# A change to a kernel

A Trainium2 kernel in raw Bass. Each change is traced through the code before it is run; then its result is given, and at the end why.

## The inputs

The reference program's inputs, by name, type and shape:

~~~text
L0_attn_x: float32 [8, 256, 128]
L0_attn_Wq: float32 [1024, 128]
L0_attn_Wk: float32 [1024, 128]
L0_attn_Wv: float32 [2048, 128]
L0_attn_Wb: float32 [16, 128]
L0_attn_Wa: float32 [16, 128]
L0_attn_A_log: float32 [16]
L0_attn_dt_bias: float32 [16]
L0_attn_Wo: float32 [128, 2048]
L0_attn_conv_q: float32 [1024, 4]
L0_attn_conv_k: float32 [1024, 4]
L0_attn_conv_v: float32 [2048, 4]
L0_ffn_weight: float32 [128, 128]
L1_attn_wq: float32 [128, 128]
L1_attn_wk: float32 [32, 128]
L1_attn_wv: float32 [32, 128]
L1_attn_wo: float32 [128, 128]
L1_ffn_Wr: float32 [8, 128]
L1_ffn_Wg: float32 [8, 512, 128]
L1_ffn_Wu: float32 [8, 512, 128]
L1_ffn_Wd: float32 [8, 128, 512]
~~~

## The kernel

This version passes the check below. Parts that the changes do not touch are left out, as marked.

~~~python
import concourse.bass as bass
from concourse import mybir
from contextlib import ExitStack
F32 = mybir.dt.float32
BF16 = mybir.dt.bfloat16
U32 = mybir.dt.uint32
ALU = mybir.AluOpType
ACT = mybir.ActivationFunctionType
AX = mybir.AxisListType
NB, T, D = 8, 256, 128
H, DK, DV = 16, 64, 128
NE, DFF = 8, 512
NP = NB // 2
NT = 16
GH = 2
NG = H // GH
NJ = GH * 4
NN = NP * NG
RK = 10
LAG = 9
# ... lines 21 to 27 stand in the diff
def program(nc, x_d, wqkv_d, conv_d, wab_d, gate_d, wo_d, sgn_d, lay2_d, wex_d,
            ident_d, bmask_d, emask_d, lmask_d, sel_d, reset_d, out_d):
    with ExitStack() as ctx:
        def sb(name, shape, dt=F32):
            return ctx.enter_context(nc.sbuf_tensor(name, shape, dt))
        def sem(name):
            return ctx.enter_context(nc.semaphore(name))
        D2 = [ctx.enter_context(nc.psum_tensor(f"pair{i}", [128, 1024], F32)) for i in range(2)]
        bank = [D2[i // 2][:, 512 * (i % 2):512 * (i % 2) + 512] for i in range(4)]
        bank += [ctx.enter_context(nc.psum_tensor(f"bank{i}", [128, 512], F32)) for i in range(4, 8)]
        X = sb("X", [128, NT, 128])
        ident = sb("ident", [128, 128])
# ... lines 40 to 62 left out
        YF = sb("YF", [128, NJ, 128])
        YP = sb("YP", [128, NJ, 64])
        XP = sb("XP", [128, NJ, 64])
        SU = sb("SU", [128, 512])
        su2 = SU[:, :].rearrange("p (r x t) -> p r x t", r=16, x=2)
        sub, tmp = su2[:, :, 0, :], su2[:, :, 1, :]
        diag = SU[:, 0:496:33]
# ... lines 70 to 74 left out
        idle = sb("idle", [128, 512], BF16)
        ones = sb("ones", [128, 32])
        spare = sb("spare", [128, 2])
        ST = sb("ST", [128, 8, 32])
# ... lines 79 to 96 stand in the diff
        RR = sb("RR", [128, 2, 4, GH])
# ... lines 98 to 105 stand in the diff
        tri = kyf[:, 520:584].rearrange("p (a b) -> p a b", a=8)
        first, full, order = kyf[:, 584:592], kyf[:, 592:600], kyf[:, 600:600 + NS]
        lane0 = kyf[:, 623:624]
# ... lines 109 to 111 left out
        PT = [[KQf[:, 4096 + 1024 * u:5120 + 1024 * u] for u in range(6)],
              [WQ[:, 1024 * u:1024 * u + 1024] for u in range(4)] + [AMf[:, 6144 + 1024 * u:7168 + 1024 * u] for u in range(2)]]
# ... lines 114 to 116 left out
        ONESM = flat(conv[:, :, :]).rearrange("p (m e) -> p m e", m=4)
        Qy, Q1, Q2 = kcf[:, 0:512], kcf[:, 512:768].bitcast(BF16), kcf[:, 768:1024].bitcast(BF16)
        Q3 = kyf[:, 624:880].bitcast(BF16)
        Ky = [KQf[0:32, 4096:4608]] + [vyf[0:32, 0:512]] * 3
        K1 = [a.bitcast(BF16) for a in [KQf[0:32, 4608:4864]] + [vyf[0:32, 512:768]] * 3]
        K2, K3 = emask[0:32, 0:256].bitcast(BF16), idle[0:32, 0:512]
        MX = [SM[:, 5632 + 32 * i:5664 + 32 * i].rearrange("p (x c g m) -> p x c g m", x=2, c=2, g=2) for i in range(2)]
        MY = [SM[:, 5696 + 16 * i:5712 + 16 * i] for i in range(2)]
        MXP = [[SM[:, o:o + 24].bitcast(BF16).rearrange("p (c k) -> p c k", c=2) for o in (5728 + 48 * i, 5752 + 48 * i)] for i in range(2)]
# ... lines 126 to 138 stand in the diff
        Ab = XPf[:, 384:416].bitcast(BF16).rearrange("p (t e) -> p t e", t=8)
        S1, W12 = XPf[:, 416:424], [XPf[:, 424 + 16 * i:440 + 16 * i].rearrange("p (k t) -> p k t", k=2) for i in range(2)]
# ... lines 141 to 143 left out
        CM2 = PPf[:, 72:256].rearrange("p (i e) -> p i e", i=NS)
        EID = PPf[:, 256:256 + NS]
        POS = [PPf[:, 280 + 16 * i:296 + 16 * i].bitcast(U32).rearrange("p (k t) -> p k t", k=2) for i in range(2)]
        IW = [PPf[:, 312 + NS * i:312 + NS * i + NS].bitcast(U32) for i in range(2)]
        (l_x, l_id, l_wq, l_cv, l_wab, l_gate, l_mask, l_wo) = (
            sem(f"l_{n}") for n in ("x", "id", "wq", "cv", "wab", "gate", "mask", "wo"))
        l_aw, l_zero, l_rep = sem("l_aw"), sem("l_zero"), [sem(f"l_rep{q}") for q in range(NP)]
        s_out = sem("s_out")
        s_set, s_zero, s_gexp = sem("s_set"), sem("s_zero"), sem("s_gexp")
        s_nst, s_nvar, s_nrs, s_nxn, s_ntr, s_nxT = (
            sem(f"s_n{n}") for n in ("st", "var", "rs", "xn", "tr", "xT"))
        s_kproj, s_kcopy, s_ktap, s_kfin, s_ksq, s_ksel = (
            sem(f"s_k{n}") for n in ("proj", "copy", "tap", "fin", "sq", "sel"))
        s_kconv, s_vconv = [sem("s_kconv0"), sem("s_kconv1")], [sem("s_vconv0"), sem("s_vconv1")]
        s_vproj, s_vcopy, s_vtap, s_vfin, s_vtr, s_vV = (
            sem(f"s_v{n}") for n in ("proj", "copy", "tap", "fin", "tr", "V"))
        s_gab, s_gd, s_ga, s_gn, s_gl, s_gs = (sem(f"s_g{n}") for n in ("ab", "d", "a", "n", "l", "s"))
        s_mk, s_gk, s_exp, s_am = (sem(f"s_{n}") for n in ("mk", "gk", "exp", "am"))
        s_fr, s_fw, s_gw, s_kt, s_nq, s_qp, s_qn = (sem(f"s_{n}") for n in ("fr", "fw", "gw", "kt", "nq", "qp", "qn"))
        s_fb, s_fd = [sem("s_fb0"), sem("s_fb1")], [sem(f"s_fd{i}") for i in range(3)]
        s_bi, s_su, s_i0, s_iy, s_ix, s_ia, s_ip, s_ib, s_ic, s_in, s_id, s_yfd, s_yfo, s_yfc = (
            sem(f"s_{n}") for n in ("bi", "su", "i0", "iy", "ix", "ia", "ip", "ib", "ic", "in", "id", "yfd", "yfo", "yfc"))
        s_bo = [sem(f"s_bo{a}") for a in range(4)]
        s_u1p, s_u1, s_v2p, s_v2, s_u2p, s_u2 = (sem(f"s_{n}") for n in ("u1p", "u1", "v2p", "v2", "u2p", "u2"))
        s_o, s_ot, s_ms, s_mt, s_r1, s_r2, s_wo, s_x = (
            sem(f"s_{n}") for n in ("o", "ot", "ms", "mt", "r1", "r2", "wo", "x"))
        s_sgn, s_sgp, s_sgx = sem("s_sgn"), sem("s_sgp"), sem("s_sgx")
        s_one = sem("s_one")
        s_pp, s_p1, s_py, s_p2, s_p3, s_vz = (sem(f"s_{n}") for n in ("pp", "p1", "py", "p2", "p3", "vz"))
        s_un, s_em = [sem("s_un0"), sem("s_un1")], [sem("s_em0"), sem("s_em1")]
        s_tp, s_cm, s_ct, s_cq, l_mx, s_sm, s_dc, s_eo, s_xa = (
            sem(n) for n in ("s_tp", "s_cm", "s_ct", "s_cq", "l_mx", "s_sm", "s_dc", "s_eo", "s_xa"))
# ... lines 176 to 182 stand in the diff
        def squares_of(t):
            return (et, vc)[t // 2 % 2][:, t % 2, :] if t < NK0 else kc[:, t % 2, :]
        def ky_of(t):
            return (ky, vy)[t // 2 % 2 if t < NK0 else 0][:, t % 2]
        def kc_of(t):
            return (kc, qb)[t // 2 % 2 if t < NK0 else 0][:, t % 2, :]
# ... lines 189 to 227 left out
        TB = (53, 76)
        TILE = [TB[i // NS] + i % NS for i in range(NTL)]
# ... lines 230 to 237 left out
        def at_tick(t, *items):
            SIDE.setdefault(t, []).extend(items)
# ... lines 240 to 260 left out
        for q, b, per in ((1, 2, 6), (2, 11, 3), (3, 27, 3)):
            for i in range(len(REP)):
                at_tick(b + i // per, ("rep", q, i))
        for p in range(NP):
            b = 12 * p + 23
            at_tick(b, ("stats", ("ex", p)))
            at_tick(b + 1, ("scale", ("ex", p)))
            at_tick(b + 2, ("norm", ("ex", p)))
            at_tick(b + 3, ("router", p))
        for S in range(2):
# ... lines 271 to 273 left out
            at_tick(b + 2, ("route", S, 2))
            at_tick(b + 3, ("route", S, 3))
# ... lines 276 to 284 stand in the diff
            at_tick(TILE[i], ("G", i))
        for i in range(NTL):
            at_tick(TILE[i] + 1, ("Y", i))
# ... lines 288 to 299 stand in the diff
            items = []
            for ch in range(2):
# ... lines 302 to 312 left out
            return items + SIDE.get(t, [])
# ... lines 314 to 356 left out
        NS_SET = 8
# ... lines 358 to 361 left out
        def _(e):
            e.dma_start(X[:, :, :], x_d.rearrange("b (c p) d -> p (b c) d", p=128)).then_inc(l_x, 16)
            e.dma_start(ident[:, :], ident_d).then_inc(l_id, 16)
# ... lines 365 to 386 left out
            def exponents(n):
# ... lines 388 to 391 left out
                for i in range(3):
# ... lines 393 to 404 left out
                    e.dma_start(ER[q % 5].rearrange("p (x t) -> p x t", t=w),
                                rows.unsqueeze(0).to_broadcast([128, 512 // w, w])).then_inc(s_fd[i], 16)
            def spread(n):
# ... lines 408 to 412 left out
                for hh in range(GH):
                    e.dma_start(FB[64 * hh:64 * hh + 64, sl, :],
                                fscr[p % 2, GH * g + hh:GH * g + hh + 1, :].to_broadcast([64, 512])).then_inc(s_fb[sl], 16)
            def blocks(n):
# ... lines 417 to 424 left out
                for a in range(4):
                    e.wait_ge(s_bo[a], 16 * n + 16)
                    rows = scratch[a].rearrange("(m c) r t -> m c (r t)", c=3)
                    for h in range(2):
                        e.dma_start(SU[32 * a + 8 * h:32 * a + 8 * h + 8, 0:496], rows[:, 0:2, 528 * h:528 * h + 496]).then_inc(s_bi, 16)
# ... lines 430 to 441 stand in the diff
                    if q == 0:
                        e.wait_ge(s_fw, 16 * NP)
                        e.wait_ge(s_gw, 16 * NP)
                        e.wait_ge(s_qp, NP)
                        e.wait_ge(s_one, 1)
                    elif q == 1:
                        e.wait_ge(s_am, 6 * NN)
                        e.wait_ge(s_gk, 3 * NN)
                        e.wait_ge(s_one, 3)
# ... lines 451 to 461 left out
            def item(kind, *a):
# ... lines 463 to 470 left out
                elif kind == "load":
                    i, = a
# ... lines 473 to 478 stand in the diff
                    e.dma_start(XSR[i % NX], xs_d[i // NS][128 * (i % NS):128 * (i % NS) + 128, :]).then_inc(l_xs[i % NX], 16)
                elif kind == "wgt":
                    i, = a
                    e.wait_ge(s_ix2, 2 * (i // NS) + 2)
                    if i >= 6:
                        e.wait_ge(s_y, i - 5)
                    else:
                        e.wait_ge(s_x, 8 * NN)
# ... lines 487 to 496 stand in the diff
                    e.dma_start(out_d[t // 2, (t % 2) * 128:(t % 2) * 128 + 128, :], X[:, t, :]).then_inc(s_out, 16)
            factors(0)
# ... lines 499 to 520 left out
        def _(e):
            def norm(key, b, sm, value):
                i = NI[key]
                e.wait_ge(s_nxn, i + 1)
                if sm is None:
                    second_bank(value)
                elif i != 1:
                    e.wait_ge(sm, value)
# ... lines 529 to 535 stand in the diff
                p = gap(s, "gates")
                if p is not None:
                    e.wait_ge(s_gd, 7 * p + 2)
                key = gap(s, "norm")
                if key is not None:
                    e.wait_ge(s_nxT, NI[key] + 1)
# ... lines 542 to 641 left out
            def half(a, lv, odd):
# ... lines 643 to 723 left out
            def out(n, hh):
# ... lines 725 to 734 left out
                for bt in range(2):
                    e.matmul(b[:, bt * 256:bt * 256 + 256], U[:, hh, 2 * bt, :], AM[:, hh, bt, 512:768],
                             start=True, stop=False, skip_group_check=True)
                    ins = e.matmul(b[:, bt * 256 + 128:bt * 256 + 256], U[:, hh, 2 * bt + 1, :], AM[:, hh, bt, 384:512],
                                   start=False, stop=True, skip_group_check=True)
# ... lines 740 to 746 stand in the diff
                ins.then_inc(s_ms, 1)
            def wout(n, hh):
# ... lines 749 to 779 left out
            for t in range(NK0):
# ... lines 781 to 789 left out
                if t == 2:
                    e.wait_ge(s_set, NS_SET - 1)
                    for o in (0, 32, 64):
                        e.matmul(bank[7][o:o + 32, :], identb[:, 0:32], idle[:, :], start=True, stop=True)
                    e.matmul(bank[4][:, :], identb[:, :], idle[:, :], start=True, stop=True)
# ... lines 795 to 801 left out
            def prep(kind, q):
                b = bank[bank_of((kind, q))]
# ... lines 804 to 810 stand in the diff
                    e.matmul(b[0:32, :], awk, x, start=True, stop=True).then_inc(s_pp, 1)
                else:
# ... lines 813 to 863 left out
            def values(kind, ch, q, c):
                if kind == "pv" and c == 0:
                    if q == 0 and ch == 0:
                        e.wait_ge(s_yfo, NN)
                        e.wait_ge(s_iy, 2 * NN)
                        e.wait_ge(s_one, 3)
# ... lines 870 to 890 left out
            def router(p):
                x = NORMS[NI["ex", p]][4]
# ... lines 893 to 897 left out
            def rank(S):
# ... lines 899 to 902 left out
                for t in range(8):
                    ins = e.matmul(b[:, t + 1:9, :], every, Ab[:, t:t + 1, :].to_broadcast([128, 8 - t, 8]), start=False, stop=t == 7,
                                   skip_group_check=True)
                ins.then_inc(s_rk, 1)
            def expert(kind, i):
                W = WR[i % 6]
# ... lines 909 to 915 stand in the diff
                        e.wait_ge(l_w[i % 6], 16 * (i // 6) + 16)
                    e.wait_ge(*free((kind, i)))
# ... lines 918 to 1012 left out
        def _(e):
            def norm(key):
# ... lines 1015 to 1018 left out
                return e.activation(home[:, 0:w * 128], b[:, 0:w * 128], ACT.Copy).then_inc(s_nxT, 1)
# ... lines 1020 to 1116 left out
            def u1(n):
# ... lines 1118 to 1120 left out
                e.activation(U[:, :, 0:4:2, :], bank[6][:, :].rearrange("p (h b n) -> p h b n", h=GH, b=2), ACT.Copy).then_inc(s_u1, 1)
            def u2(n):
                e.wait_ge(s_u2p, n + 1)
                e.activation(U[:, :, 1:4:2, :], bank[6][:, :].rearrange("p (h b n) -> p h b n", h=GH, b=2), ACT.Copy).then_inc(s_u2, 1)
            def ot(n, hh):
# ... lines 1126 to 1129 left out
                e.activation(OT(n)[:, hh, :], obank(n, hh)[:, :], ACT.Copy).then_inc(s_ot, 1)
            norm(("l0", 0))
            e.wait_ge(s_set, NS_SET - 1)
# ... lines 1133 to 1160 left out
            def item(kind, *a):
                if kind == "Q":
# ... lines 1163 to 1168 left out
                    e.activation(Q1, bank[bank_of((kind, q))][:, :], ACT.Copy).then_inc(s_p1, 1)
                elif kind == "QQ":
                    q, = a
                    e.wait_ge(s_py, 2 * q + 1)
                    e.activation(Q2, Qy, ACT.Copy).then_inc(s_p2, 1)
                elif kind == "K":
# ... lines 1175 to 1181 left out
                    e.activation(K1[q], bank[bank_of((kind, q))][0:32, :], ACT.Copy).then_inc(s_p1, 1)
                elif kind == "KK":
                    q, = a
                    e.wait_ge(s_py, 2 * q + 2)
                    e.activation(K2, Ky[q], ACT.Copy).then_inc(s_p2, 1)
                elif kind == "V":
                    q, = a
                    e.wait_ge(s_pp, 3 * q + 3)
                    e.wait_ge(s_one, 3 if q else 1)
# ... lines 1191 to 1197 left out
                elif kind == "turn":
# ... lines 1199 to 1202 left out
                    e.activation(MXT[ch][x], bank[7][0:24, 0:256], ACT.Copy).then_inc(s_cq, 1)
# ... lines 1204 to 1215 left out
                elif kind == "T":
                    i, = a
                    e.wait_ge(s_et, i + 1)
                    if i >= 2:
                        e.wait_ge(s_u, i - 1)
                    e.activation(XST[i % 2], bank[7][:, 0:128], ACT.Copy).then_inc(s_xt, 1)
# ... lines 1222 to 1225 left out
                        e.wait_ge(s_h, i - 1)
                    e.activation(RG[i % 2], bank[4][:, :], ACT.Relu).then_inc(s_rg, 1)
# ... lines 1228 to 1236 stand in the diff
                        item(*it)
            for s in range(LAG, NN + LAG + 3):
# ... lines 1239 to 1290 left out
        def _(e):
            def norm(key, part=0):
# ... lines 1293 to 1296 left out
                elif key[0] == "sg":
                    e.wait_ge(s_x, 8 * NG * (key[1] + 1))
                elif key[0] == "at":
                    e.wait_ge(s_sgx, key[1] + 1)
                elif key[0] == "ex":
                    e.wait_ge(s_xa, 2 * key[1] + 2)
                s = st[:, i % 2, :]
                st6, mv, rs = (s[:, o:o + k * 4].rearrange("p (k w) -> p k w", k=4) for o, k in ((0, 6), (24, 2), (32, 2)))
                if part < 2:
                    for k in range(w):
                        ins = e.bn_stats(st6[:, k, :], X[:, t0 + k, :])
# ... lines 1308 to 1315 left out
                e.tensor_scalar(rs[:, 0:w, 0], mv[:, 0:w, 1], 1e-5, None, ALU.add).then_inc(s_nvar, 1)
            def norm2(key):
                i = NI[key]
                _, _, t0, w, _ = NORMS[i]
                s = st[:, i % 2, :]
                mv, rs = (s[:, o:o + k * 4].rearrange("p (k w) -> p k w", k=4) for o, k in ((24, 2), (32, 2)))
                e.wait_ge(s_nrs, i + 1)
# ... lines 1323 to 1329 stand in the diff
                return kc_of(t).rearrange("p (b t) -> p b t", b=2)
            def v2(v):
                return vc[:, v % 2, :].rearrange("p (b t) -> p b t", b=2)
            def tap(c, y, ct, s_c, m, k):
                if k:
                    e.wait_ge(s_c, 3 * m + k)
                e.scalar_tensor_tensor(c, y[:, :, k:k + 256], conv[:, ct, k:k + 1], c, ALU.mult, ALU.add).then_inc(s_c, 1)
# ... lines 1337 to 1347 left out
            def gates1(p):
                e.wait_ge(s_gab, 2 * p + 2)
                b = bank[2]
                e.tensor_scalar(gx, b[0:80, :], gate[:, 1:2], None, ALU.add).then_inc(s_gd, 1)
                e.tensor_copy(gB, b[96:112, :]).then_inc(s_gd, 1)
            def gates2(p, k):
                d = 7 * p
                if k == 0:
                    e.wait_ge(s_ga, 6 * p + 6)
                    e.scalar_tensor_tensor(gl, gx, 0.0, gl, ALU.max, ALU.add).then_inc(s_gd, 1)
                elif k == 1:
                    e.wait_ge(s_gd, d + 3)
                    e.tensor_scalar(gl, gl, gate[:, 5:6], None, ALU.mult).then_inc(s_gd, 1)
                elif k == 2:
                    e.scalar_tensor_tensor(gE, gB, 0.0, gE, ALU.min, ALU.subtract).then_inc(s_gd, 1)
                elif k == 3:
                    e.wait_ge(s_gd, d + 4)
                    e.tensor_tensor_scan(gc, reset, gl, 0.0, ALU.mult, ALU.add).then_inc(s_gd, 1)
                else:
                    e.wait_ge(s_gd, d + 6)
                    e.tensor_scalar(gc[32:48, :], gE, 0.6931471805599453, None, ALU.add).then_inc(s_gd, 1)
            def lengths1(p):
# ... lines 1370 to 1374 left out
                e.tensor_scalar(nq, bank[7][64:80, :], 1e-12, 1e-6, ALU.max, ALU.mult).then_inc(s_nq, 1)
# ... lines 1376 to 1381 left out
            def lengths2(p):
                e.wait_ge(s_gl, p + 1)
                e.wait_ge(s_gd, 7 * p + 7)
                e.scalar_tensor_tensor(gn, gn, gate[:, 3:4], gc, ALU.mult, ALU.add).then_inc(s_gs, 1)
# ... lines 1386 to 1403 left out
            def inv_turn(n):
# ... lines 1405 to 1407 left out
                e.transpose(flat(PP[:, :, :]).rearrange("p (t m) -> p t m", t=16),
                            sub.rearrange("p r t -> p t r").unsqueeze(2).to_broadcast([128, 16, 2, 16])).then_inc(s_i0, 1)
            def inv_y0(n):
                e.wait_ge(s_i0, 3 * n + 1)
                e.tensor_tensor(Y0[:, :, :].rearrange("p j (c t) -> p j c t", c=2),
                                flat(PP[:, :, :]).rearrange("p (t m) -> p t m", t=16)[:, :, 0:16].rearrange("p t (c j) -> p j c t", c=2),
                                mask16.rearrange("p (c t) -> p c t", c=2).unsqueeze(1).to_broadcast([128, NJ, 2, 16]), ALU.mult).then_inc(s_i0, 1)
# ... lines 1415 to 1417 left out
            def inv_p0(n):
                e.wait_ge(s_ia, 2 * n + 1)
                e.tensor_scalar(PP0[:, :, 0:16], bank[4][:, 0:128].rearrange("p (j t) -> p j t", t=16), odd16, None, ALU.mult).then_inc(s_ip, 1)
# ... lines 1421 to 1424 left out
            def inv_w0(n):
# ... lines 1426 to 1429 left out
                e.tensor_tensor(YP[:, :, :].rearrange("p j (y t) -> p j y t", y=2), Y0[:, :, :].unsqueeze(2).to_broadcast([128, NJ, 2, 32]),
                                mask32.rearrange("p (y t) -> p y t", y=2).unsqueeze(1).to_broadcast([128, NJ, 2, 32]), ALU.mult).then_inc(s_i0, 1)
# ... lines 1432 to 1508 left out
            def top(ch, q, x):
# ... lines 1510 to 1516 left out
                e.scalar_tensor_tensor(my, mx, -1.0, part(0), ALU.mult, ALU.subtract).then_inc(s_tp, 1)
# ... lines 1518 to 1521 left out
            def route(S, k):
# ... lines 1523 to 1530 left out
                if k == 0:
                    e.wait_ge(s_lg, 2 * S + 2)
                    e.wait_ge(s_rd, then(e.tensor_reduce(S1, LG, AX.X, ALU.max)))
                    then(e.tensor_tensor(LG, LG, wide8(S1), ALU.subtract))
                elif k == 1:
                    e.wait_ge(s_re, S + 1)
                    e.wait_ge(s_rd, then(e.tensor_reduce(S1, SC, AX.X, ALU.add)))
                    e.wait_ge(s_rd, then(e.reciprocal(S1, S1)))
                    e.wait_ge(s_rd, then(e.tensor_tensor(SC, SC, wide8(S1), ALU.mult)))
                    e.wait_ge(s_rd, then(e.tensor_reduce(W12[S][:, 0, :], SC, AX.X, ALU.max)))
                    e.wait_ge(s_rd, then(e.tensor_tensor(EQ, SC, wide8(W12[S][:, 0, :]), ALU.is_equal)))
                elif k == 2:
                    e.wait_ge(s_rd, then(e.tensor_tensor(EQ, EQ, first.unsqueeze(1).to_broadcast([128, 8, 8]), ALU.mult)))
                    e.wait_ge(s_rd, then(e.tensor_reduce(S1, EQ, AX.X, ALU.max)))
                    e.wait_ge(s_rd, then(e.tensor_tensor(O1, EQ, wide8(S1), ALU.is_equal)))
                    e.wait_ge(s_rd, then(e.scalar_tensor_tensor(SC, O1, -2.0, SC, ALU.mult, ALU.add)))
                    e.wait_ge(s_rd, then(e.tensor_reduce(W12[S][:, 1, :], SC, AX.X, ALU.max)))
                elif k == 3:
                    e.wait_ge(s_rd, then(e.tensor_tensor(EQ, SC, wide8(W12[S][:, 1, :]), ALU.is_equal)))
                    e.wait_ge(s_rd, then(e.tensor_tensor(EQ, EQ, first.unsqueeze(1).to_broadcast([128, 8, 8]), ALU.mult)))
                    e.wait_ge(s_rd, then(e.tensor_reduce(S1, EQ, AX.X, ALU.max)))
                    e.wait_ge(s_rd, then(e.tensor_tensor(O2, EQ, wide8(S1), ALU.is_equal)))
                    then(e.tensor_tensor(Ab, O1, O2, ALU.add))
                elif k == 4:
                    e.wait_ge(s_rd, then(e.tensor_tensor(WS, W12[S][:, 0, :], W12[S][:, 1, :], ALU.add)))
                    e.wait_ge(s_rd, then(e.tensor_scalar(WS, WS, 1.1920928955078125e-07, None, ALU.add)))
                    e.wait_ge(s_rd, then(e.reciprocal(WS, WS)))
                    then(e.tensor_tensor(W12[S], W12[S], WS.unsqueeze(1).to_broadcast([128, 2, 8]), ALU.mult))
                elif k == 5:
# ... lines 1560 to 1562 left out
                    e.wait_ge(s_rd, then(e.tensor_tensor(CMP, wide8(RK9[:, 8, :]), full.unsqueeze(1).to_broadcast([128, 8, 8]), ALU.is_gt)))
                    e.wait_ge(s_rd, then(e.tensor_reduce(TL, CMP, AX.X, ALU.add)))
                    e.wait_ge(s_rd, then(e.tensor_tensor(CMP, TL.unsqueeze(1).to_broadcast([128, 8, 8]), tri, ALU.mult)))
                    e.wait_ge(s_rd, then(e.tensor_reduce(START, CMP, AX.X, ALU.add)))
                    then(e.tensor_tensor(END, START, TL, ALU.add))
                elif k == 6:
                    e.wait_ge(s_rd, then(e.scalar_tensor_tensor(RK9[:, 0:8, :], START.unsqueeze(1).to_broadcast([128, 8, 8]), 128.0, RK9[:, 0:8, :],
                                                                ALU.mult, ALU.add)))
                    then(e.tensor_tensor(EQ, RK9[:, 0:8, :], O1, ALU.mult))
                    e.wait_ge(s_rd, then(e.tensor_tensor(CMP, RK9[:, 0:8, :], O2, ALU.mult)))
                    then(e.tensor_reduce(POSf[:, 0, :], EQ, AX.X, ALU.add))
                    e.wait_ge(s_rd, then(e.tensor_reduce(POSf[:, 1, :], CMP, AX.X, ALU.add)))
                    e.tensor_copy(POS[S], POSf).then_inc(s_ix2, 1)
                else:
                    e.wait_ge(s_rd, then(e.tensor_tensor(CM2, END.unsqueeze(1).to_broadcast([128, NS, 8]),
                                                         order.unsqueeze(2).to_broadcast([128, NS, 8]), ALU.is_le)))
                    e.wait_ge(s_rd, then(e.tensor_reduce(EID, CM2, AX.X, ALU.add)))
                    e.wait_ge(s_rd, then(e.tensor_scalar(EID, EID, 7.0, 128.0, ALU.min, ALU.mult)))
                    e.tensor_scalar(IW[S], EID, lane0, None, ALU.add).then_inc(s_ix2, 1)
            def item(kind, *a):
# ... lines 1583 to 1594 left out
                elif kind == "max":
# ... lines 1596 to 1598 left out
                    if u == 0:
                        e.tensor_reduce(MX[ch][:, x, 0, :, :].rearrange("p g m -> p (g m)"), D2[ch][:, :].rearrange("p (a t) -> p a t", a=8),
                                        AX.X, ALU.max).then_inc(s_em[ch], 1)
                    else:
                        e.tensor_reduce(MX[ch][:, x, 1, :, 2 * u - 2:2 * u], D2[ch][:, :].rearrange("p (g m t) -> p g m t", g=2, m=2),
                                        AX.X, ALU.max).then_inc(s_em[ch], 1)
                    if u == 2:
                        top(ch, q, x)
                elif kind == "ctx":
# ... lines 1608 to 1613 left out
                    e.tensor_tensor(CT[ch], bank[5][:, 0:256], RC[ch], ALU.mult).then_inc(s_dc, 1)
                elif kind == "fin":
# ... lines 1616 to 1618 left out
                    e.tensor_tensor(X[:, t:t + 2, :], X[:, t:t + 2, :], bank[5][:, 0:256].rearrange("p (t n) -> p t n", t=2),
                                    ALU.add).then_inc(s_xa, 1)
                elif kind == "stats":
# ... lines 1622 to 1627 stand in the diff
                    p, = a
                    e.wait_ge(s_rp, p + 1)
# ... lines 1630 to 1633 left out
                elif kind == "U":
# ... lines 1635 to 1637 left out
                    if i >= 2:
                        e.wait_ge(s_y, i - 1)
                    e.tensor_tensor(HB[i % 2], bank[6][:, :], RG[i % 2], ALU.mult).then_inc(s_h, 1)
# ... lines 1641 to 1651 stand in the diff
                        item(*it)
            for s in range(LAG, NN + LAG + 3):
                g, i, j, w = s - LAG, s - LAG - 1, s - LAG - 2, s - LAG - 3
# ... lines 1655 to 1665 left out
                for it in PREP0.get(s - 1, []):
# ... lines 1667 to 1717 left out
        def _(e):
# ... lines 1719 to 1726 left out
            e.wait_ge(s_set, 2)
            norm(("l0", 0))
            e.wait_ge(s_set, NS_SET - 1)
            e.wait_ge(l_mask, 64)
            e.tensor_copy(emaskb[:, :, :], emask[:, :].rearrange("p (k t) -> p k t", k=2)).then_inc(s_zero, 1)
            e.memset(YF[:, :, :], 0.0).then_inc(s_zero, 1)
            e.memset(SU[:, :], 0.0).then_inc(s_zero, 1)
            e.memset(PP0[:, :, :], 0.0).then_inc(s_zero, 1)
            e.wait_ge(s_zero, 4)
            def substitute(n, late):
# ... lines 1737 to 1741 left out
                for k in range(14, 0, -1):
# ... lines 1743 to 1746 left out
                    e.tensor_tensor(tmp[:, 0:k, 0:15 - k], sub[:, 0:k, k:k + 1].to_broadcast([128, k, 15 - k]),
                                    sub[:, k:k + 1, k + 1:16].to_broadcast([128, k, 15 - k]), ALU.mult).then_inc(s_su, 1)
# ... lines 1749 to 1752 left out
            def scaled(n):
# ... lines 1754 to 1757 left out
                e.tensor_tensor(KT2[:, n % 2], KQ[:, n % RK, :, 0, :], FB[:, n % 2, :].rearrange("p (b t) -> p b t", b=2),
                                ALU.mult).then_inc(s_kt, 1)
# ... lines 1760 to 1765 left out
            def item(kind, *a):
# ... lines 1767 to 1772 left out
                elif kind == "KK":
                    q, = a
                    e.wait_ge(s_p2, 2 * q + 2)
                    if q == 0:
                        e.wait_ge(l_zero, 32)
                    e.tensor_tensor(K3, Ky[q], K2, ALU.subtract).then_inc(s_p3, 1)
# ... lines 1779 to 1805 stand in the diff
            for s in range(LAG, NN + LAG + 3):
                g, w = s - LAG, s - LAG - 3
# ... lines 1808 to 1815 left out
                if s == 34:
# ... lines 1817 to 1819 left out
                    e.memset(KQf[:, 2048:4096], 0.0).then_inc(s_one, 1)
                if s == 38: item("QQ", 0)
                if s == 39: item("KK", 0)
                if g == NN:
# ... lines 1824 to 1829 left out
                    e.memset(flat(conv[:, :, :]), 0.0).then_inc(s_one, 1)
                    e.wait_ge(s_one, 2)
                    for m in range(4):
                        ins = e.memset(ONESM[:, m, 8 * m:8 * m + 8], 1.0)
                    ins.then_inc(s_one, 1)
# ... lines 1835 to 1844 left out
def kernel(**inputs):
# ... lines 1846 to 1851 left out
    f4 = np.float32
# ... lines 1853 to 1888 left out
    def packed(a):
        return c((np.asarray(a, f4).view(np.uint32) >> 16).astype(np.uint16)).view(f4)
    full = lambda v: np.broadcast_to(np.asarray(v, f4).reshape(1, -1), (128, np.asarray(v).size))
    arrays["lay2"] = np.concatenate([
        i["L1_attn_wq"].reshape(2, 2, 4, 8, 128).transpose(1, 3, 0, 2, 4).reshape(128, 128).T,
        i["L1_attn_wk"].reshape(2, 2, 8, 128).transpose(1, 2, 0, 3).reshape(32, 128).T,
# ... lines 1895 to 1897 left out
        packed(c(np.where(s < t, f4(-1e30), f4(0)))),
        packed((s < t).astype(f4)),
        packed(np.ones((128, 128), f4)),
        full(e[None, :] < e[:, None]),
        full(8 - e),
# ... lines 1903 to 1908 stand in the diff
        i["L1_ffn_Wu"].transpose(0, 2, 1),
        i["L1_ffn_Wd"].transpose(0, 2, 1).reshape(8, 4, 128, 128).transpose(0, 2, 1, 3).reshape(8, 128, 512),
    ], axis=2).reshape(1024, 1536)
    order = ("x", "wqkv", "conv", "wab", "gate", "wo", "sgn", "lay2", "wex", "ident", "bmask", "emask", "lmask", "sel", "reset")
# ... lines 1913 to 1915 left out
    args = [nc.dram_tensor(k, v.shape, _mybir.dt.from_np(v.dtype), kind="ExternalInput").ap() for k, v in arrays.items()]
    out = nc.dram_tensor("out_0_dram", (NB, T, D), _mybir.dt.float32, kind="ExternalOutput").ap()
    program(nc, *args, out)
    res = _run(nc, [arrays], core_ids=[0])
    return res.results[0]["out_0_dram"]
~~~

## The check

Each version is built for the chip and then run in the instruction-level simulator with its race detector on. The run must end, and the outputs must be finite and agree with the reference within bounds. A version can fail by a data race, a semaphore race, a deadlock, NaN or inf, wrong values, a read of memory that it has not written, or a refusal by the build. The simulator fills memory that was never written with NaN and refuses most reads of bytes that still belong to an earlier tile.

## Change 1, to the kernel above

~~~diff
--- before.py
+++ after.py
@@ -21,7 +21,7 @@
 NS = 23
 NTL = 2 * NS
 LAY2 = 624
-NX = 8
+NX = 6
 def flat(a):
     names = "abcde"[:len(a.shape) - 1]
     return a.rearrange("p " + " ".join(names) + " -> p (" + " ".join(names) + ")")
@@ -79,18 +79,21 @@
         scratch = nc.dram_tensor("scratch", (4, 12, 32, 32), F32, kind="Internal").ap()
         fscr = nc.dram_tensor("fscr", (2, H, 512), F32, kind="Internal").ap()
         dscr = nc.dram_tensor("dscr", (2, H, 512), F32, kind="Internal").ap()
-        xs_d = [nc.dram_tensor(f"xs{i}", (NS * 128, 128), F32, kind="Internal").ap() for i in range(2)]
-        ys_d = [nc.dram_tensor(f"ys{i}", (NS * 128, 128), F32, kind="Internal").ap() for i in range(2)]
+        xs_d = [nc.dram_tensor(f"xs{i}", (NS * 128, 130), F32, kind="Internal").ap() for i in range(2)]
+        ys_d = [nc.dram_tensor(f"ys{i}", (17 * 128, 128), F32, kind="Internal").ap() for i in range(2)]
         PP = sb("PP", [128, NJ, 64])
         QN = sb("QN", [128, 2, 4, H])
         Vt = sb("V", [128, 4, GH, 4, 128])
         U = sb("U", [128, GH, 4, 128])
         ky = sb("ky", [128, 2, 2, 259])
         vy = sb("vy", [128, 2, 2, 259])
-        kc = sb("kc", [128, 2, 512])
+        KC = sb("kc", [128, 1040])
+        kc = KC[:, 0:1024].rearrange("p (a t) -> p a t", a=2)
         vc = sb("vc", [128, 2, 512])
-        et = sb("et", [128, 2, 512])
-        qb = sb("qb", [128, 2, 512])
+        ET = sb("et", [128, 1040])
+        et = ET[:, 0:1024].rearrange("p (a t) -> p a t", a=2)
+        QB = sb("qb", [128, 1040])
+        qb = QB[:, 0:1024].rearrange("p (a t) -> p a t", a=2)
         xT = sb("xnT", [128, 3, 512])
         xn = sb("xn", [128, 4, 128])
         st = sb("st", [128, 2, 40])
@@ -98,8 +101,8 @@
         sgn = sb("sgn", [128, 128])
         ER = [SM[:, 0:512], SM[:, 512:1024], SM[:, 5632:6144], et[:, 0, :], et[:, 1, :]]
         KQf, AMf, Vf = flat(KQ[:, :, :, :, :]), flat(AMt[:, :, :, :, :]), flat(Vt[:, :, :, :, :])
-        YFf, kyf, vyf, etf, qbf = flat(YF[:, :, :]), flat(ky[:, :, :, :]), flat(vy[:, :, :, :]), flat(et[:, :, :]), flat(qb[:, :, :])
-        Uf, kcf, vcf = flat(U[:, :, :, :]), flat(kc[:, :, :]), flat(vc[:, :, :])
+        YFf, kyf, vyf, etf, qbf = flat(YF[:, :, :]), flat(ky[:, :, :, :]), flat(vy[:, :, :, :]), ET[:, :], QB[:, :]
+        Uf, kcf, vcf = flat(U[:, :, :, :]), KC[:, :], flat(vc[:, :, :])
         lay2 = kyf[:, 0:LAY2]
         awq, awk, awv, awo, wr = (kyf[:, o:o + k] for o, k in ((0, 128), (128, 32), (160, 32), (192, 128), (320, 8)))
         amaskT, below, every = (kyf[:, o:o + 64].bitcast(BF16) for o in (328, 392, 456))
@@ -126,13 +129,17 @@
         MXT = [[SM[0:24, o:o + 128].bitcast(BF16) for o in (5824 + 256 * i, 5952 + 256 * i)] for i in range(2)]
         RC = [Uf[:, 512 * i:512 * i + 256] for i in range(2)]
         CT = [Uf[:, 512 * i + 256:512 * i + 512] for i in range(2)]
+        PPf2 = flat(PP[:, :, :])[:, 376:376 + NX].bitcast(U32)
         XE = [a.rearrange("p (t n) -> p t n", t=8) for a in (etf, qbf)]
-        XSR = [kcf[:, 128 * k:128 * k + 128] for k in range(NX)]
+        XSR = [kcf[:, 130 * k:130 * k + 130] for k in range(NX)]
+        place = kyf[:, 880:888]
+        IDX = [PPf2[:, k:k + 1] for k in range(NX)]
         XST = [YFf[:, 384 + 128 * k:512 + 128 * k] for k in range(2)]
-        YB = [YFf[:, 640 + 128 * k:768 + 128 * k] for k in range(3)]
+        YB = [YFf[:, 640 + 128 * k:768 + 128 * k] for k in range(3)] + [SU[:, 128 * k:128 * k + 128] for k in range(3)]
+        NY = len(YB)
         RG = [vcf[:, 512 * k:512 * k + 512] for k in range(2)]
         HB = [vyf[:, 512 * k:512 * k + 512] for k in range(2)]
-        GB = [[Vf[:, 3072 + 256 * i + 128 * k:3072 + 256 * i + 128 * k + 128] for k in range(2)] for i in range(4)]
+        GB = [a.rearrange("p (t k n) -> p t k n", t=4, k=2) for a in (Vf[:, 3072:4096], AMf[:, 8192:9216])]
         WR = [AMf[:, 1536 * k:1536 * k + 1536] for k in range(4)] + [Vf[:, 1536 * k:1536 * k + 1536] for k in range(2)]
         XPf, PPf = flat(XP[:, :, :]), flat(PP[:, :, :])
         LG, SC, EQ, O1, O2, CMP = (XPf[:, o:o + 64].rearrange("p (t e) -> p t e", t=8) for o in (0, 64, 128, 192, 256, 320))
@@ -176,7 +183,8 @@
         RD, RD4 = 34, 17
         s_rp, s_lg, s_rd, s_re, s_rk, s_rkd, s_ix2 = (sem(f"s_{n}") for n in ("rp", "lg", "rd", "re", "rk", "rkd", "ix2"))
         l_sc, l_xs, l_w, l_ys, l_g = (sem("l_sc0"), sem("l_sc1")), [sem(f"l_xs{k}") for k in range(NX)], [sem(f"l_w{k}") for k in range(6)], [
-            sem(f"l_ys{k}") for k in range(3)], [sem(f"l_g{k}") for k in range(4)]
+            sem(f"l_ys{k}") for k in range(6)], [sem(f"l_g{k}") for k in range(2)]
+        s_place = sem("s_place")
         s_et, s_xt, s_g, s_u, s_rg, s_h, s_y, s_ye, s_xo = (sem(f"s_{n}") for n in ("et", "xt", "g", "u", "rg", "h", "y", "ye", "xo"))
         def ct_of(t):
             return (1 - t % 2) * 8 + (t // 2) % 8
@@ -276,9 +284,9 @@
             at_tick(b + 4, ("rank", S), ("route", S, 4), ("route", S, 5))
             at_tick(b + 5, ("route", S, 6))
             at_tick(b + 6, ("route", S, 7))
-            for h in range(8):
-                t = b + 5 + (2 * h // 3 if S else h)
-                at_tick(t, ("scat", S, h, t))
+            for m in range(16):
+                t = b + 5 + m // (3 if S else 2)
+                at_tick(t, ("scat", S, m, t))
         for i in range(NTL):
             at_tick(TILE[i] - 1, ("T", i))
         for i in range(NTL):
@@ -288,12 +296,14 @@
         for i in range(NTL):
             at_tick(TILE[i], ("U", i))
         for i in range(NTL):
-            at_tick(TILE[i] + 1, ("store", i))
+            at_tick(TILE[i], ("place", i))
+            at_tick({67: 70, 68: 73, 69: 73, 70: 73, 71: 73, 72: 73}.get(TILE[i] + 1, TILE[i] + 1), ("back", i))
             at_tick(max(TILE[i] - 6, TB[i // NS] - 2), ("load", i))
             at_tick(TILE[i - 6] + 2 if i >= 6 else TB[0] - 8 + i, ("wgt", i))
         for t in range(NT):
-            b = TB[1] + 3 + 2 * t if t < 8 else TILE[-1] + 2 + t - 8
-            at_tick(b, ("res", t))
+            b = TB[1] + 3 + 2 * t if t < 8 else TILE[-1] + 2
+            if t % 4 == 0:
+                at_tick(b, ("res", t // 4))
             at_tick(b + 2, ("add", t), ("out", t))
         NTICK = max(SIDE) + 1
         def tick(t):
@@ -430,12 +440,12 @@
             def weights():
                 e.wait_ge(s_kconv[0], 3 * NN)
                 e.wait_ge(s_kconv[1], 3 * NN)
-                e.dma_start(lay2, lay2_d).then_inc(l_aw, 16)
+                e.dma_start(lay2, lay2_d[:, 0:LAY2]).then_inc(l_aw, 16)
+                e.dma_start(place, lay2_d[:, LAY2 + 130:LAY2 + 138]).then_inc(l_aw, 16)
             def clear():
-                e.wait_ge(s_set, NS_SET - 1)
-                z = idle[:, 0:256].bitcast(F32)
                 for S in range(2):
-                    e.dma_start(xs_d[S].rearrange("(i p) c -> p i c", p=128), z.unsqueeze(1).to_broadcast([128, NS, 128])).then_inc(l_zero, 16)
+                    e.dma_start(xs_d[S].rearrange("(i p) c -> p i c", p=128),
+                                lay2_d[:, LAY2:LAY2 + 130].unsqueeze(1).to_broadcast([128, NS, 130])).then_inc(l_zero, 16)
             def replicate(q, k):
                 side, jj, gp = REP[k]
                 if k == 0:
@@ -473,6 +483,7 @@
                     e.wait_ge(l_sc[i // NS], 256)
                     if i >= NX:
                         e.wait_ge(s_et, i - NX + 1)
+                        e.wait_ge(s_place, i - NX + 1)
                     else:
                         e.wait_ge(l_rep[3], 16 * len(REP))
                         e.wait_ge(s_p3, 2 * NP)
@@ -487,10 +498,16 @@
                     row = nc.values_load(IW[i // NS][0:1, i % NS:i % NS + 1], engines=[mybir.EngineType.SP], min_val=0, max_val=896,
                                          skip_runtime_bounds_check_because="the index is 128 times a count of at most 7")
                     e.dma_start(WR[i % 6], wex_d[bass.ds(row, 128), :]).then_inc(l_w[i % 6], 16)
-                elif kind == "store":
-                    i, = a
-                    e.wait_ge(s_ye, i + 1)
-                    e.dma_start(ys_d[i // NS][128 * (i % NS):128 * (i % NS) + 128, :], YB[i % 3]).then_inc(l_ys[i % 3], 16)
+                elif kind == "res":
+                    u, = a
+                    S, half = u // 2, u % 2
+                    for k in range(NY):
+                        e.wait_ge(l_ys[k], 16 * len([i for i in range(NS * (S + 1)) if i % NY == k]))
+                    if S:
+                        e.wait_ge(s_xo, 8 * half + 8)
+                    for k in range(2):
+                        r = 1024 * k + 512 * half
+                        e.dma_start(GB[half][:, :, k, :], ys_d[S][r:r + 512, :].rearrange("(t p) n -> p t n", p=128)).then_inc(l_g[half], 16)
                 elif kind == "out":
                     t, = a
                     e.wait_ge(s_xo, 2 * t + 2)
@@ -529,7 +546,7 @@
                 if i:
                     e.wait_ge(s_nxT, i)
                 for k in range(4):
-                    a = XE[key[1] // 2][:, 4 * (key[1] % 2) + k, :] if key[0] == "ex" else xn[:, k, :]
+                    a = XE[key[1] // 2][:, 4 * (key[1] % 2) + k, 0:128] if key[0] == "ex" else xn[:, k, :]
                     ins = e.transpose(b[:, k * 128:(k + 1) * 128], a, ident[:, :])
                 ins.then_inc(s_ntr, 1)
             def gap_wait(s):
@@ -740,7 +757,7 @@
                 ins.then_inc(s_o, 1)
             def squares(n):
                 e.wait_ge(s_ot, 2 * n + 2)
-                qv = flat(qb[:, :, :]).rearrange("p (x a i) -> p x a i", a=4, i=32)
+                qv = QB[:, 0:1024].rearrange("p (x a i) -> p x a i", a=4, i=32)
                 for a in range(4):
                     ins = e.matmul(bank[6][32 * a:32 * a + 32, 0:256].rearrange("p (x i) -> p x i", i=32), ones[:, :], qv[:, :, a, :],
                                    start=True, stop=True)
@@ -804,7 +821,7 @@
                 x = NORMS[NI["at", q]][4]
                 e.wait_ge(*free((kind, q)))
                 if kind == "Q":
-                    e.wait_ge(l_aw, 16)
+                    e.wait_ge(l_aw, 32)
                     e.wait_ge(s_nxT, NI["at", q] + 1)
                     e.matmul(b[:, :], awq, x, start=True, stop=True).then_inc(s_pp, 1)
                 elif kind == "K":
@@ -909,7 +926,7 @@
                 if kind == "T":
                     e.wait_ge(l_xs[i % NX], 16 * (i // NX) + 16)
                     e.wait_ge(*free(("T", i)))
-                    e.transpose(bank[7][:, 0:128], XSR[i % NX], ident[:, :]).then_inc(s_et, 1)
+                    e.transpose(bank[7][:, 0:128], XSR[i % NX][:, 0:128], ident[:, :]).then_inc(s_et, 1)
                 elif kind in ("G", "U"):
                     if kind == "G":
                         e.wait_ge(s_xt, i + 1)
@@ -1228,9 +1245,9 @@
                 elif kind == "Y":
                     i, = a
                     e.wait_ge(s_y, i + 1)
-                    if i >= 3:
-                        e.wait_ge(l_ys[i % 3], 16 * (i // 3))
-                    e.activation(YB[i % 3], bank[7][:, 0:128], ACT.Copy).then_inc(s_ye, 1)
+                    if i >= NY:
+                        e.wait_ge(l_ys[i % NY], 16 * (i // NY))
+                    e.activation(YB[i % NY], bank[7][:, 0:128], ACT.Copy).then_inc(s_ye, 1)
             def more(s, k):
                 for t in MORE.get((s, k), []):
                     for it in tick(t):
@@ -1323,7 +1340,7 @@
                 if i:
                     e.wait_ge(s_ntr, i)
                 for k in range(w):
-                    a = XE[key[1] // 2][:, 4 * (key[1] % 2) + k, :] if key[0] == "ex" else xn[:, k, :]
+                    a = XE[key[1] // 2][:, 4 * (key[1] % 2) + k, 0:128] if key[0] == "ex" else xn[:, k, :]
                     ins = e.tensor_scalar(a, X[:, t0 + k, :], mv[:, k, 0:1], rs[:, k, 0:1], ALU.subtract, ALU.mult)
                 ins.then_inc(s_nxn, 1)
             def k2(t):
@@ -1622,6 +1639,15 @@
                     norm(*a)
                 elif kind == "scale":
                     norm2(*a)
+                    key = a[0]
+                    if key[0] == "ex" and key[1] % 2 == 0:
+                        e.tensor_copy(XE[key[1] // 2][:, :, 128], place)
+                elif kind == "place":
+                    i, = a
+                    e.wait_ge(l_xs[i % NX], 16 * (i // NX) + 16)
+                    if i >= NX:
+                        e.wait_ge(l_ys[(i - NX) % NY], 16 * ((i - NX) // NY) + 16)
+                    e.tensor_scalar(IDX[i % NX], XSR[i % NX][:, 128:129], XSR[i % NX][:, 129:130], None, ALU.add).then_inc(s_place, 1)
                 elif kind == "signed":
                     signed(NP - 1, bank[4])
                 elif kind == "router":
@@ -1641,11 +1667,11 @@
                 elif kind == "add":
                     t, = a
                     S = t // 8
-                    e.wait_ge(l_g[t % 4], 32 * (t // 4) + 32)
+                    e.wait_ge(l_g[t // 4 % 2], 32 * S + 32)
                     for k in range(2):
                         if k:
                             e.wait_ge(s_xo, 2 * t + 1)
-                        e.scalar_tensor_tensor(X[:, t, :], GB[t % 4][k], W12[S][:, k, t % 8:t % 8 + 1], X[:, t, :], ALU.mult, ALU.add).then_inc(s_xo, 1)
+                        e.scalar_tensor_tensor(X[:, t, :], GB[t // 4 % 2][:, t % 4, k, :], W12[S][:, k, t % 8:t % 8 + 1], X[:, t, :], ALU.mult, ALU.add).then_inc(s_xo, 1)
             def more(s, k):
                 for t in MORE.get((s, k), []):
                     for it in tick(t):
@@ -1779,27 +1805,28 @@
                 elif kind == "stats":
                     norm(*a)
                 elif kind == "scat":
-                    S, h, t = a
+                    S, m, t = a
+                    h, k = m % 8, m // 8
                     e.wait_ge(s_ix2, 2 * S + 1)
                     if S:
                         e.wait_ge(s_et, t - TB[0] + 1)
                     else:
                         e.wait_ge(s_un[1], t - 6)
                     if h == 0:
-                        e.wait_ge(l_zero, 32)
-                    for k in range(2):
-                        e.indirect_dma_start(xs_d[S], bass.IndirectOffsetOnAxis(ap=POS[S][:, k, h:h + 1], axis=0), XE[S][:, h, :],
-                                             None).then_inc(l_sc[S], 16)
-                elif kind == "res":
-                    t, = a
-                    S = t // 8
-                    for k in range(3):
-                        e.wait_ge(l_ys[k], 16 * len([i for i in range(NS * (S + 1)) if i % 3 == k]))
-                    if t >= 4:
-                        e.wait_ge(s_xo, 2 * t - 6)
-                    for k in range(2):
-                        e.indirect_dma_start(GB[t % 4][k], None, ys_d[S], bass.IndirectOffsetOnAxis(ap=POS[S][:, k, t % 8:t % 8 + 1], axis=0)).then_inc(
-                            l_g[t % 4], 16)
+                        if k == 0:
+                            e.wait_ge(l_zero, 32)
+                        else:
+                            e.wait_ge(l_sc[S], 128)
+                        e.memset(XE[S][:, :, 129], 1024.0 * k).then_inc(s_one, 1)
+                        e.wait_ge(s_one, 2 * S + k + 4)
+                    e.indirect_dma_start(xs_d[S], bass.IndirectOffsetOnAxis(ap=POS[S][:, k, h:h + 1], axis=0), XE[S][:, h, :],
+                                         None).then_inc(l_sc[S], 16)
+                elif kind == "back":
+                    i, = a
+                    e.wait_ge(s_ye, i + 1)
+                    e.wait_ge(s_place, i + 1)
+                    e.indirect_dma_start(ys_d[i // NS], bass.IndirectOffsetOnAxis(ap=IDX[i % NX], axis=0), YB[i % NY], None).then_inc(
+                        l_ys[i % NY], 16)
             norm(("l0", 1))
             scaled(0)
             causal(0)
@@ -1903,6 +1930,8 @@
         full(128 * e),
         full(np.arange(23)),
         r[:, None].astype(f4),
+        full(np.where(np.arange(130) == 128, 2048, 0)),
+        (128 * e[None, :] + r[:, None]).astype(f4),
     ], axis=1).astype(f4)
     arrays["wex"] = np.concatenate([
         i["L1_ffn_Wg"].transpose(0, 2, 1),
~~~

### Trace

1. Hunks in order.
- `NX` 8 to 6: `XSR`, `l_xs`, `IDX` ring.
- `xs_d` rows 130 wide; `ys_d` becomes `17 * 128` rows; `KC`, `ET`, `QB` become [128, 1040], with `kc`, `et`, `qb` as views of columns 0:1024.
- `etf`, `qbf`, `kcf` are the whole 1040 columns.
- New `PPf2`/`IDX` (PP 376:382), `place` (kyf 880:888), `XSR` 130 wide, `YB` six slots (three in `SU`), `GB` two halves in `Vf` and `AMf`.
- `l_ys` six, `l_g` two, new `s_place`.
- Schedule: 16 `scat` items per S; `place`, `back` replace `store`; `res` once per four tiles.
- `weights()` two DMAs on `l_aw`; `clear()` sources `lay2_d`, loses `s_set` wait.
- SP `load` waits `s_place`; SP `res` as plain DMAs on `l_g[half]`.
- PE: `0:128` slices, `qv` from `QB`, `l_aw` 32.
- ACT `Y`: ring of `NY`.
- DVE: `tensor_copy` of `place` into `XE[..][:, :, 128]`; `place` item; `add` indices.
- Pool: `scat` with memset of column 129 on `s_one`; `back` scatter.
- Host: `lay2` gains 130 + 8 columns.

2. Shapes. `XE` is 1040/8 = 130 per tile. `XSR` ends at 6·130 = 780 of 1040. `place` 880:888 starts where `Q3` (624:880) ends, inside `kyf` (2·2·259 = 1036). `IW[1]` ends at 312+23+23 = 358, below `PPf2` at 376. `GB[0]` starts at 3072, where `WR[5]` ends. `GB[1]` needs `AMf` to reach 9216; `PT` uses up to 8192 and the shape of `AMt` is left out. SBUF grows by 3·16·4 = 192 bytes per partition. `lay2` is 624+130+8 = 762 columns; `LAY2 + 130:LAY2 + 138` is 754:762, in range.

3. Index arithmetic. Column 128 is `128*h + p`, column 129 is `1024*k`, so the sum is at most 7·128+127+1024 = 2047. Cleared rows carry 2048 + 0, inside 2176 rows. `res` reads `r = 1024*k + 512*half`: u=0 reads 0:512 and 1024:1536; u=3 reads 512:1024 and 1536:2048 of `ys_d[1]`. Every token-and-k row there is scattered once. Row 2048 is named by many partitions of one `back`. The Trainium skill, page "DMA: Bandwidth & Descriptors", says a repeated scatter index keeps one writer's data; that row is never read. Two `back` DMAs in flight can both write row 2048, ordered only through ring waits: a possible DRAM write-write overlap.

4. `s_one` count. Printed increments before the change reach 3 (`KQf` memset, `conv` memset, `ONESM`). The new memset at (S,k) = (0,0), (0,1), (1,0), (1,1) gives 4, 5, 6, 7, and `2*S + k + 4` gives 4, 5, 6, 7. All increments are on Pool and each new one is waited at once; the count agrees, provided the `g == NN` block precedes the first `scat`, which the left-out lines decide.

5. Is the k=1 memset ordered after the k=0 scatters that read column 129? `e.wait_ge(l_sc[S], 128)` is met only when all eight k=0 DMAs have finished, since no k=1 DMA is issued before it. `load` waits 256 = 16·16. Both hold.

6. Who writes column 128 before the scatter reads it? `e.tensor_copy(XE[key[1] // 2][:, :, 128], place)` runs on DVE at `scale` of p=0 (tick 24) and p=2 (tick 48). It has no `then_inc`. Pool waits `s_ix2 >= 2*S + 1`, incremented by a later DVE `tensor_copy(POS[S], POSf)`. The Trainium skill, page "PSUM — Partial Sum Buffer", states the VectorE queue is strict FIFO, and dozens of waited instructions lie between; the order rests on that, not on an increment of the copy itself. The read of `place` follows `l_aw >= 32` through PE `Q` and the attention chain up to `s_xa`, which `norm` waits for key `ex`. The 16-to-32 change avoids a wait met by either DMA.

7. `XSR` reuse. `load` i ≥ 6 overwrites slot i%6, read by PE `T` (i−6) and DVE `place` (i−6). It waits `s_et >= i-5` and `s_place >= i-5`: closed. Ticks: load 6 at tick max(59−6, 51) = 53, `place` 0 at tick 53, whose waits are `l_xs[0]` from load 0 at tick 51. No cycle. The SP stalls on a same-tick DVE item only.

8. `IDX` reuse. `place` i=6 writes `IDX[0]`, read by `back` 0; it waits `l_ys[0] >= 16`. For i=45: `l_ys[3] >= 16*6+16 = 112`; backs 3, 9, …, 39 number seven. Each `l_ys[k]` has one DMA in flight, because `back` i waits `s_ye >= i+1`, and `Y` i waits `l_ys[i%6] >= 16*(i//6)`.

9. Does the delayed `back` close a cycle? i = TILE−53. Back 13 moves from tick 67 to 70; backs 14 to 18 move to 73; back 19 stays at 73, appended after them in order. `place` 19 (tick 72) needs back 13 (70); `place` 20 (73) needs back 14 (73), which needs `Y` 14 (68) and `place` 14 (67). `Y` 19 (73) needs back 13; `Y` 20 (74) needs back 14. Loads of S=1 start at tick 74 and wait `l_sc[1] >= 256`; the S=1 scatters wait `s_et >= t - 52`, at most T(t−53), scheduled at tick t−1. The base `b` is left out; with loads at 74 the scatters span about ticks 68 to 73, and T 20 needs load 20 (tick 67), which needs `place` 14. No wait points forward into a cycle.

10. `res`. u=0 at tick 79, u=1 at 87: counts over i<23 give `l_ys` targets 64 for k=0..4 and 48 for k=5. Backs of S=1 begin at tick 77, so `l_ys[5]` may already be higher. Could back 23 fill the target? It follows back 17 by the `Y` wait, so 48 implies backs 5, 11, 17 done. u=2,3 at tick 100 wait `s_xo >= 8` and `>= 16`, the adds of t 0..3 and 4..7 that read that half. `add` waits `l_g` 32 or 64, both DMAs complete. On SP at tick 100, the `out` items of t<8 precede (last at 95). Closed.

11. Aliases. `YB[3..5]` in `SU` and `GB` in `Vf`/`AMf`: earlier users belong to layer 0 and the attention; `Y` follows `wgt`, which waits `s_x >= 8*NN`, and `res` follows all expert tiles. The memset of column 129 of `XE[1]` (`QB`) follows `s_ix2 >= 3`, after `norm2` wrote the same buffer. `XE[0]` tile 7 covers 910:1040; columns 1024:1038 are written by `norm2`, so the scatter reads no unwritten bytes. `clear()` no longer reads `idle`, so dropping `s_set` is sound; its source repeats, which the DMA page permits.

12. Operands. `tensor_scalar` with an fp32 pointer scalar and U32 output matches values below 2^24, exact in the fp32 ALU; both inputs start at partition 0.

13. Weighing. No certain fault is found. Possible ones, ranked: unordered writes to row 2048 by consecutive `back` DMAs (step 3), then the copy without increment (step 6). The riskiest new access is that copy into column 128, closed by `e.wait_ge(s_ix2, 2 * S + 1)`. The forecast is a pass, with a data race as the main alternative.

Verdict before the run: it passes the check (chance of passing: 60 in 100).

### Result

The version failed with a data race.

~~~text
RaceCondition: Single-core race (core 0)
WRITE(ys0) without proper synchronization with prior op WRITE(ys0) that updates l_ys2 to 16, but this WRITE only waited on l_ys2 >= 0. Both are SDMA packets (numbered per (queue, engine) ring, over the whole run, in the order their producers registered them): prior is packets on SWDGE queue 0 (qPoolDynamic) engines 2,3,4,5,6,7,8,9,10,11,12,13,14,15 (#18 on engine 0); current is packets on SWDGE queue 0 (qPoolDynamic) engines 8,9,10,11,12,13,14,15 (#21 on engine 0): the two DMAs spray these bytes over their engines differently (or the simulator does not know which engine moves which byte of one [cut]
Prior Instruction I-21952 :  PL DMACopy out=[dt.float32@ys0_set:[[128, 2176], [1, 128]]] in=[dt.float32@YF_set+896:[[1024, 128], [1, 128]], dt.uint32@PP_set+378:[[512, 128], [1, 1]], R[Pool_last_index_21950]] queue=qPoolDynamic mode=Copy oob_is_err=True cce_op=AluOpType.bypass single_packet=False ant_dge_precooked=False  update:S[l_ys2]+=16
Current Instruction I-21970 :  PL DMACopy out=[dt.float32@ys0_set:[[128, 2176], [1, 128]]] in=[dt.float32@SU_set+256:[[512, 128], [1, 128]], dt.uint32@PP_set+381:[[512, 128], [1, 1]], R[Pool_last_index_21968]] queue=qPoolDynamic mode=Copy oob_is_err=True cce_op=AluOpType.bypass single_packet=False ant_dge_precooked=False  update:S[l_ys5]+=16
~~~

## Trying a fix

Step 3 found it. `l_ys2` is back 2 and `l_ys5` back 5, both scattering padded lanes to row 2048 of `ys0`; back 5 never waits for back 2. Each `back` must wait for its predecessor within one `ys_d`, for both values of S.

~~~diff
--- before.py
+++ after.py
@@ -1826,4 +1826,6 @@
                     e.wait_ge(s_ye, i + 1)
                     e.wait_ge(s_place, i + 1)
+                    if i % NS:
+                        e.wait_ge(l_ys[(i - 1) % NY], 16 * ((i - 1) // NY) + 16)
                     e.indirect_dma_start(ys_d[i // NS], bass.IndirectOffsetOnAxis(ap=IDX[i % NX], axis=0), YB[i % NY], None).then_inc(
                         l_ys[i % NY], 16)
~~~

Pool waits for the full count of back i-1, issued earlier on Pool, so all writes to row 2048 become ordered by a chain, and no new cycle arises. For i=5 the wait is `l_ys[4]` at 16; the next increment of that semaphore comes later on Pool. The remaining risk is a hidden fault in the later `res` reads or in the `GB` aliases over left-out shapes, which the run had not reached. Chance of passing: 82 in 100.

The patched version passed the check.

The pass confirms that the race on `ys0` is gone and that no further fault shows; the patched version was not run on a chip. The message names the whole of `ys0` and no row; that the shared row is 2048 follows from the code, since every other row that is named is named by one slot alone. The wait cures the fault for the check, in both values of S. It gives up the overlap of neighbouring `back` DMAs, also where a full tile names no dummy row. The other place to mend is the index 2048 in `full(np.where(np.arange(130) == 128, 2048, 0))`, with dummy rows per slot and a larger `ys_d`.

## Why change 1 failed

The Trainium skill, page "DMA: Bandwidth & Descriptors", states that a shared queue does not order a DMA's accesses after an earlier DMA's writes, and that the completion semaphore is what does. Before the change each `store` wrote its own 128 rows of `ys_d`, so no two tiles shared a row and no such wait was needed. `res` reads only rows below 2048, so by the code a chip's output would be unharmed (not run).

On a chip. Only the checker objects to this; by the code and the pages no harm to the result on a chip follows (not run).

The trace in hindsight. Step 3 named the fault, "a possible DRAM write-write overlap", and left it open. It accepted "ordered only through ring waits" without counting those waits, and leaned on "that row is never read", which excuses nothing in a check that fails on unordered writes. The guards `if i >= NX:` and `if i >= NY:` show no `l_ys` wait among backs 0 to 5, and later only a wait on tile i−6. With 23·128 = 2944 slots for 2048 token-and-k rows (1024 tokens, two experts each), 896 slots per S keep index 2048, seven tiles' worth. Step 13 ranked this first and still forecast a pass. Its "consecutive" was too narrow: the pair was 2 and 5.

Step 11's "`res` follows all expert tiles" is false for u = 0, 1 (ticks 79, 87); `GB` is safe from the weight loads there because it lies outside `WR`. Step 6's copy without an increment remains in the patched version; that simulator pass settles nothing about the chip.

To carry over. When a change adds an indirect scatter that sends padding to a dummy row, count which DMAs can name that row and check that each pair has a completion-semaphore wait between them, or rows of its own. A row that is never read still races in the check.
